# A change to a kernel

A Trainium2 kernel in raw Bass. Each change is traced through the code before it is run; then its result is given, and at the end why.

## The inputs

From the reference program:

~~~python
kernel_name = 'mk_prb_d1_jaxref_r8_73d949'
_drawn_inputs = setup_inputs
def setup_inputs(seed: int=0):
    np.random.seed(seed)
    _w = jnp.asarray
    def _L0_attn_setup():
        import jax, jax.numpy as jnp
        import numpy as np
        from math import sqrt
        ROPE_BASE = 6000.0
        def _rope_tables(seq_len, rope_dim, dtype):
            inv_freq = 1.0 / ROPE_BASE ** (jnp.arange(0, rope_dim, 2, dtype=jnp.float32) / rope_dim)
            t = jnp.arange(seq_len, dtype=jnp.float32)
            freqs = jnp.outer(t, inv_freq)
            emb = jnp.concatenate([freqs, freqs], axis=-1)
            return (jnp.cos(emb).astype(dtype), jnp.sin(emb).astype(dtype))
        def _rotate_half(x):
            x1, x2 = jnp.split(x, 2, axis=-1)
            return jnp.concatenate([-x2, x1], axis=-1)
        key = jax.random.key(seed)
        k1, k2, k3 = jax.random.split(key, 3)
        B, S, D = (2, 256, 128)
        H, DK = (16, 64)
        x = jax.random.normal(k1, (B, S, D), dtype=jnp.float32)
        W_qkv = jax.random.normal(k2, (3, H, DK, D), dtype=jnp.float32) * 0.02
        W_o = jax.random.normal(k3, (D, H * DK), dtype=jnp.float32) * 0.02
        return {'x': x, 'W_qkv': W_qkv, 'W_o': W_o}
    _L0_attn_in = _L0_attn_setup()
    def _L0_ffn_setup():
        import jax, jax.numpy as jnp
        import numpy as np
        TOP_K = 2
        key = jax.random.key(seed)
        ks = jax.random.split(key, 5)
        B, T, D, F, E = (2, 256, 128, 512, 8)
        x = jax.random.normal(ks[0], (B, T, D), dtype=jnp.float32)
        router_w = jax.random.normal(ks[1], (D, E + 1), dtype=jnp.float32) * 0.02
        router_b = jax.random.normal(ks[2], (E + 1,), dtype=jnp.float32) * 0.02
        w1 = jax.random.normal(ks[3], (E, D, F), dtype=jnp.float32) * 0.02
        w2 = jax.random.normal(ks[4], (E, F, D), dtype=jnp.float32) * 0.02
        return {'x': x, 'router_w': router_w, 'router_b': router_b, 'w1': w1, 'w2': w2}
    _L0_ffn_in = _L0_ffn_setup()
    _d = {'L0_attn_x': _L0_attn_in['x'], 'L0_attn_W_qkv': _L0_attn_in['W_qkv'], 'L0_attn_W_o': _L0_attn_in['W_o'], 'L0_ffn_router_w': _L0_ffn_in['router_w'], 'L0_ffn_router_b': _L0_ffn_in['router_b'], 'L0_ffn_w1': _L0_ffn_in['w1'], 'L0_ffn_w2': _L0_ffn_in['w2']}
    _x0 = _d['L0_attn_x']
    _d['L0_attn_x'] = jax.random.normal(jax.random.fold_in(jax.random.key(seed), 1), (32, 256, 128), dtype=_x0.dtype)
    del _x0
    return _d
def setup_inputs(seed=0):
    import zlib
    import numpy as np
    out = dict(_drawn_inputs(seed))
    spreads = {}
    factors = {'L0_ffn_router_b': 4.64,
     'L0_ffn_w1': 5.693,
     'L0_ffn_w2': 5.602,
     'L0_attn_W_qkv': 2.808,
     'L0_attn_W_o': 2.831}
    for name, (base, spread) in spreads.items():
        noise = np.random.default_rng([zlib.crc32(name.encode()), seed]).standard_normal(out[name].shape)
        drawn = base * np.exp(spread * noise) if base else spread * noise
        out[name] = jnp.asarray(drawn.astype(out[name].dtype))
    for name, factor in factors.items():
        out[name] = (out[name] * factor).astype(out[name].dtype)
    return out
~~~

## The kernel

This version passes the check below. Parts that the changes do not touch are left out, as marked.

~~~python
from contextlib import ExitStack
import concourse.bass as bass
from concourse import mybir
F32 = mybir.dt.float32
F16 = mybir.dt.float16
I16 = mybir.dt.int16
I32 = mybir.dt.int32
ALU = mybir.AluOpType
ACT = mybir.ActivationFunctionType
AX = mybir.AxisListType
P = 128
B, SEQ, D = 32, 256, 128
H, DK = 16, 64
ROPE = DK // 2
E, F = 8, 512
NT = B * SEQ // P
TPS = SEQ // P
GRP = 4
NG = H // GRP
FB = F // P
TOP = 2
MID = B // 2
PER = NT // MID
EARLY = 4
ET = 2 * P
MAX_T = NT * P // ET
TILES = TOP * NT * P // ET + E
SPARE = P
ROWS = SPARE + TILES * ET
BODY = 4
BITS = E.bit_length() - 1
BACKS = 4
LC = 16
NL = NT // LC
LQ = LC // 4
W_SCALE = 64.0
UNSCALE = 1.0 / W_SCALE
EPS = 1e-5
MASKED = 3.0e38
PW = P + 2 * P
PROLOGUE = [("rest", 0), ("rest", 1), ("rope", 0), ("rope", 1), ("rest", 2), ("rest", 3), ("rope", 2), ("rope", 3),
            ("v_low", 0), ("v_low", 1)]
PAIRS = H // 2
OPENERS = ((0, "rope", 0), (0, "rest", 0), (1, "rope", 1), (1, "rest", 1), (2, "v_high", 0), (2, "rest", 2),
           (3, "rope", 2), (3, "v_high", 1), (4, "rope", 3), (4, "rest", 3))
USUAL = ((0, "rope", 1), (0, "rest", 2), (1, "rope", 2), (1, "rest", 3), (2, "rope", 3), (2, "v_high", 0),
         (4, "v_high", 1))
AHEAD = ((5, "rest", 0), (6, "rope", 0), (7, "rest", 1))
OUTPUT_OF = {0: (5, 1), 1: (3, 2)}
LAST_OUTPUT = 6
VALUES = ((6, "v_low", 0), (7, "v_low", 1))
PJ_BANKS = 2
ROPES = 4
STACKED = 16
LO_HI = ((1, 0), (0, 1), (0, 0))
MIX_AT = 3
EARLY_AT = ((), (0, 1), (2, 3), (), (), (), (), ())
T_LAG, PV_LAG, OUT_LAG, INV_LAG, SPLIT_LAG, BACK_LAG = 1, 2, 2, 3, 4, 2
DVE_TURNED = (2, 4, 6, 8)
QUAD = 4
OUTPUTS = 3
SUMS = 2 * QUAD
OPENING, FORMER, TURN, REOPEN, LATTER, FINAL = range(6)
FILLS = (OPENING, REOPEN)
# ... lines 65 to 77 left out
UNITS = [(None, None, kind, j, 0) for kind, j in PROLOGUE]
# ... lines 79 to 84 left out
def sent_into(tile, n):
    return n if tile >= PER else 0
def attention_and_experts(nc, x, wqk, wvo, rw, rb, experts, tables, sorted_x, sorted_y, out):
    with ExitStack() as ctx:
        def sb(name, shape, dt):
            return ctx.enter_context(nc.sbuf_tensor(name, shape, dt))
        def sem(name):
            return ctx.enter_context(nc.semaphore(name))
# ... lines 93 to 111 left out
        ident = sb("ident", [P, P], F32)
# ... lines 113 to 119 left out
        def view(at, words, dt=F32):
            v = arena[:, at:at + words]
            return v if dt == F32 else v.bitcast(dt)
        STACK0, V, ROT, W, STACK1, PART, OT0, OT1, TURNED, ROPED, MASKS = (
            n * 1024 for n in (0, 4, 6, 7, 11, 15, 19, 21, 23, 24, 25))
# ... lines 125 to 133 left out
        names, at = {}, STACK1 + 3712
# ... lines 135 to 147 left out
        v_sb = view(V, 2048).rearrange("p (t n) -> p t n", t=TPS)
# ... lines 149 to 151 left out
        by_cos, by_sin = (view(TURNED + i * 512, 512).rearrange("p (c t) -> p c t", c=2) for i in range(2))
        roped = [view(ROPED + i * 512, 512).rearrange("p (c t) -> p c t", c=2) for i in range(2)]
        probs = sb("probs", [P, 4, PW], F32)
        masked = view(MASKS, 4 * PW).rearrange("p (i n) -> p i n", i=4)
        probsT = sb("probsT", [P, 4, PW], F32)
        half, variance, squares, skip = (probsT[:, 0, i * NT:(i + 1) * NT] for i in range(4))
        neg_max = sb("neg_max", [P, 4, TPS], F32)
        total = sb("total", [P, SUMS, TPS], F32)
        inv_total = sb("inv_total", [P, SUMS, TPS], F32)
        inv_parts = sb("inv_parts", [P, 2, SUMS, TPS], F16)
        ident_h = sb("ident_h", [P, P], F16)
        o_whole = sb("o_whole", [P, OUTPUTS, SEQ], F32)
        rot_q, rot_k = (view(ROT + i * 512, 2 * SEQ).rearrange("p (f t) -> p f t", f=2) for i in range(2))
        causal = sb("causal", [P, 2 * P], F32)
        raw_e = [view((OT0 if e < EARLY else PART) + e % EARLY * 2 * F, 2 * F) for e in range(E)]
        w_all = view(W, E * 2 * F, F16).rearrange("p (e l k f) -> p e l k f", e=E, l=2, k=2)
# ... lines 168 to 175 left out
        ys = [stage[:, 2 * i:2 * i + 2, :] for i in range(2)]
        bank = [ctx.enter_context(nc.psum_tensor(f"bank{i}", [P, 512], F32)) for i in range(8)]
        PJ, SC, TP = bank[0:2], bank[2:4], bank[4:6]
        PV = [b[:, 0:SEQ] for b in bank[6:8]]
        INV = [b[:, SEQ:2 * SEQ] for b in bank[6:8]]
        LG = bank[6:8]
        XB, HB, YB = bank[0:2], bank[2:6], bank[6:8]
        x_in = [sem(f"x_in{i}") for i in range(NL)]
# ... lines 184 to 186 left out
        zeroed, made = sem("zeroed"), sem("made")
# ... lines 188 to 200 left out
        k_stacked = [sem(f"k_stacked{r}") for r in range(GRP)]
        s_ready, s_masked, exp_done, inv_done, t_ready, pv_done = (sem(n) for n in (
            "s_ready", "s_masked", "exp_done", "inv_done", "t_ready", "pv_done"))
        inv_hi, inv_ready, inv_turned = (sem(n) for n in ("inv_hi", "inv_ready", "inv_turned"))
        t_out = [sem("t_out_dve"), sem("t_out_act")]
        o_out, o_scaled, o_hi, o_done = sem("o_out"), sem("o_scaled"), sem("o_hi"), sem("o_done")
        y_done = sem("y_done")
        xs_in = [sem(f"xs_in{i}") for i in range(BODY)]
        xs_ready, xs_high, xs_done = (sem(n) for n in ("xs_ready", "xs_high", "xs_done"))
# ... lines 210 to 212 left out
        gathered = [sem(f"gathered{i}") for i in range(BACKS)]
        combined, stored = sem("combined"), sem("stored")
        block = ctx.enter_context(nc.Block())
        MADE = 6
        ZEROED = 3 + E + 1 + 3
        sorted_x2 = nc.dram_tensor("sorted_x2_dram", (ROWS, D), F32, kind="Internal").ap()
        x_tiles = x.rearrange("b (t p) d -> p (b t) d", p=P)
# ... lines 220 to 224 left out
        WQK = [(4 * unit + c, head_rows(unit, c)) for unit in range(4) for c in range(4)]
        def by_head(w):
            return w.rearrange("p (r g n) -> p r g n", r=GRP, g=2)
        def evicted(b, s):
            before = sum(1 for turned in DVE_TURNED if turned <= s)
            return (t_out[0], 4 * b + before) if s in DVE_TURNED else (t_out[1], 12 * b + s + 1 - before)
        def past(b, p, lag):
            return (b, p - lag) if p >= lag else None if b in (0, MID) else (b - 1, p - lag + PAIRS)
        def former_samples(body):
            body(0, 0, OPENING)
            for b in range(1, MID - 1):
                body(b, b % 2, FORMER)
            body(MID - 1, 1, TURN)
# ... lines 238 to 241 left out
            body(B - 1, 1, FINAL)
        def units_at(b, p):
            return [(kind, j, of, u, PJ[u % PJ_BANKS]) for u, (at, period, kind, j, of) in enumerate(UNITS) if (at, period) == (b, p)]
        def due(b, p, lag):
            then = past(b, p, lag)
            return units_at(*then) if then else []
        def parts(kind, j):
# ... lines 249 to 255 left out
        def bank_free(u):
            _, _, kind, j, of = UNITS[u - PJ_BANKS]
            return read_out(kind, j, of)
        @block.sync
        def _(sp):
# ... lines 261 to 274 left out
            def load_expert(e):
                sp.dma_start(raw_e[e], experts[:, e * 2 * F:(e + 1) * 2 * F]).then_inc(raw_in[e], 16)
# ... lines 277 to 279 left out
            def stack_q(n, parity):
                sp.wait_ge(rest_lo, 4 * n + 2)
                sp.wait_ge(q_rope_lo, 2 * n + 2)
                for r in range(GRP):
                    stack(q_part, q_stack[parity], q_stacked, r)
            def stack_k(n, parity):
                sp.wait_ge(rest_lo, 4 * n + 4)
                sp.wait_ge(k_rope_lo, 2 * n + 2)
                for r in range(GRP):
                    stack(k_part, k_stack[parity], k_stacked, r)
            stack_q(0, 0)
            stack_k(0, 0)
            sp.wait_ge(split, 3)
            for e in range(EARLY):
                load_expert(e)
            clear(sorted_x2, cleared_second)
            def sample(b, parity, at):
                if at == OPENING:
                    sp.wait_ge(owned, 1)
                if at != FINAL:
                    stack_q(b + 1, 1 - parity)
                    stack_k(b + 1, 1 - parity)
                if at == TURN:
                    for r in range(GRP):
                        sp.wait_ge(q_stacked[r], STACKED * (b + 2))
                        sp.wait_ge(k_stacked[r], STACKED * (b + 2))
                    for e in range(EARLY, E):
                        load_expert(e)
                if at in (REOPEN, LATTER, FINAL):
                    store_former(b)
                if b >= MID + 2:
                    store_own(b - 2)
            def store_former(b):
                u = b - MID
                sp.wait_ge(combined, TOP * PER * u + TOP * TPS)
                tiles_at = slice(TPS * u, TPS * u + TPS) if isinstance(u, int) else bass.ds(TPS * u, TPS)
                sp.dma_start(out_tiles[:, tiles_at, :], acc[:, tiles_at, :]).then_inc(stored, 16)
            def store_own(b):
                sp.wait_ge(y_done, TPS * b + TPS)
                tiles_at = slice(TPS * b, TPS * b + TPS) if isinstance(b, int) else bass.ds(TPS * b, TPS)
                sp.dma_start(out_tiles[:, tiles_at, :], acc[:, tiles_at, :]).then_inc(stored, 16)
            former_samples(sample)
            def load(i, k):
                at = SPARE + i * ET
                for rows, to in ((sorted_x, xs), (sorted_x2, xs_second)):
                    tile = rows[at:at + ET, :] if isinstance(i, int) else rows[bass.ds(at, ET), :]
                    sp.dma_start(to[k], tile.rearrange("(k p) d -> p k d", p=P)).then_inc(xs_in[k], 16)
            for n in range(TOP):
                sp.wait_ge(sent[n], 16 * sends_until(n, NT, 0))
            sp.wait_ge(exp_done, H * MID)
            sp.wait_ge(y_done, TPS * (MID - 1))
            for i in range(BODY):
                load(i, i)
            def body(n, last):
                for k in range(BODY):
                    i = BODY * n + k
                    if not last:
                        sp.wait_ge(xs_ready, i + 1)
                        load(i + BODY, k)
                    sp.wait_ge(y2_done, i + 1)
                    at = SPARE + i * ET
                    rows = sorted_y[at:at + ET, :] if isinstance(i, int) else sorted_y[bass.ds(at, ET), :]
                    sp.dma_start(rows.rearrange("(k p) d -> p k d", p=P), ys[k % 2]).then_inc(ys_out[k % 2], 16)
            with sp.Fori(0, TILES // BODY - 1) as n:
                body(n, False)
# ... lines 345 to 350 left out
        def _(pool):
# ... lines 352 to 359 left out
            nc.gpsimd.memset(causal[:], 0.0).then_inc(zeroed, 1)
            nc.gpsimd.memset(half, -0.5).then_inc(zeroed, 1)
            for e in range(E + 1):
                nc.gpsimd.memset(rank[:, e:e + 1], float(E + 1 - e)).then_inc(zeroed, 1)
            nc.gpsimd.memset(below, 1.0).then_inc(zeroed, 1)
            nc.gpsimd.memset(ones, 1.0).then_inc(zeroed, 1)
            nc.gpsimd.memset(zero_rows, 0.0).then_inc(zeroed, 1)
            pool.wait_ge(zeroed, ZEROED)
            nc.gpsimd.affine_select(out=ident[:], in_=ident[:], compare_op=ALU.not_equal, fill=1.0, base=0,
                                    pattern=[[-1, P]], channel_multiplier=1).then_inc(made, 1)
            nc.gpsimd.affine_select(out=causal[:, P:2 * P], in_=causal[:, P:2 * P], compare_op=ALU.is_ge,
                                    fill=MASKED, base=0, pattern=[[-1, P]], channel_multiplier=1).then_inc(made, 1)
            nc.gpsimd.affine_select(out=below, in_=below, compare_op=ALU.is_gt, fill=0.0, base=0,
                                    pattern=[[1, P]], channel_multiplier=-1).then_inc(made, 1)
            nc.gpsimd.iota(lane_i[:], pattern=[[0, 1]], base=0, channel_multiplier=1).then_inc(made, 1)
            nc.gpsimd.iota(grid_i, pattern=[[1, TILES]], base=0, channel_multiplier=0).then_inc(made, 1)
            pool.wait_ge(made, MADE - 1)
            nc.gpsimd.tensor_copy(ident_h[:], ident[:]).then_inc(made, 1)
            for i in range(NL):
                ts = slice(i * LC, (i + 1) * LC)
                pool.wait_ge(var_done, i + 1)
                nc.gpsimd.tensor_tensor(rstd[:, ts], variance[:, ts], half[:, ts], ALU.pow).then_inc(rstd_done, 1)
            def rope_add(j, m):
                if j >= 2:
                    pool.wait_ge(q_rope_lo, 2 * m + j - 1)
                elif not (isinstance(m, int) and m == 0):
                    pool.wait_ge(k_rope_lo, 2 * m + j - 1)
                pool.wait_ge(turn_done, ROPES * m + j + 1)
                r = roped[j % 2]
                nc.gpsimd.tensor_tensor(r[:, 0, :], by_cos[:, 0, :], by_sin[:, 1, :], ALU.subtract)
                nc.gpsimd.tensor_tensor(r[:, 1, :], by_cos[:, 1, :], by_sin[:, 0, :], ALU.add).then_inc(rope_sum, 1)
            for j in range(ROPES):
                rope_add(j, 0)
# ... lines 393 to 450 left out
            def sample(b, parity, at):
                for p in range(PAIRS):
                    then = past(b, p, SPLIT_LAG)
                    if then:
                        o_split(8 * then[0] + then[1], then[1], then[0] % 2)
                    for kind, j, of, u, psum in due(b, p, 2):
                        if kind == "rope" and j < 2:
                            q_rope_low(j, of)
                    if b < MID:
                        if p % TOP == 0:
                            normalise_row(b, p // TOP)
                        send(b, p)
                    else:
                        gather(b, p)
                    for kind, j, of, u, psum in units_at(b, p):
                        if kind == "rope":
                            rope_add(j, of)
                    if p == MIX_AT:
                        if b >= MID:
                            mix(b)
                        elif b > 0:
                            mix(b - 1)
            def rest_of(b):
                if b == MID - 1:
                    mix(b)
                for p in range(PAIRS - SPLIT_LAG, PAIRS):
                    o_split(8 * b + p, p, b % 2)
# ... lines 478 to 486 left out
        def _(act):
# ... lines 488 to 533 left out
            for n, (kind, j) in enumerate(PROLOGUE):
# ... lines 535 to 540 left out
                if n == 1:
                    act.wait_ge(logits_done, 1)
                    nc.scalar.activation(prob, logit, ACT.Exp).then_inc(exp_logits, 1)
            def split_high(e):
                act.wait_ge(raw_in[e], 16)
                nc.scalar.activation(w_hi[:, e, :, :], raw_e[e].rearrange("p (k f) -> p k f", k=2),
                                     ACT.Copy, scale=W_SCALE).then_inc(raw_hi, 1)
            for e in range(EARLY):
                split_high(e)
            def t_evict(G, s):
                act.wait_ge(t_ready, G + 1)
                if not (isinstance(G, int) and G < 4):
                    act.wait_ge(pv_done, G - 3)
                nc.scalar.activation(probsT[:, s % 4, :], TP[s % 2][:, 0:PW], ACT.Copy).then_inc(t_out[1], 1)
            def o_copy(J, j):
                act.wait_ge(inv_turned, J + 1)
                if J >= OUTPUTS:
                    act.wait_ge(o_done, J - OUTPUTS + 1)
                nc.scalar.activation(o_whole[:, J % OUTPUTS, :], PV[j % 2], ACT.Copy).then_inc(o_out, 1)
            def exps(b, s, at_first):
                G = 16 * b + s
                act.wait_ge(s_masked, G + 1)
                if not (at_first and s < 4):
                    act.wait_ge(t_ready, G - 3)
                if not (at_first and s < SUMS) and s % QUAD == 0:
                    act.wait_ge(inv_done, G // QUAD - 1)
                for t, (at, w) in enumerate(((0, P), (P, 2 * P))):
                    last = nc.scalar.activation(probs[:, s % 4, at:at + w], masked[:, s % 4, at:at + w], ACT.Exp,
                                                bias=neg_max[:, s % 4, t:t + 1], scale=-1.0,
                                                accum_out=total[:, s % SUMS, t:t + 1])
                last.then_inc(exp_done, 1)
            def sample(b, parity, at):
                for p in range(PAIRS):
                    turned(past(b, p, OUT_LAG))
                    then = past(b, p, INV_LAG)
                    if then:
                        o_copy(8 * then[0] + then[1], then[1])
                    for s in (2 * p, 2 * p + 1):
                        exps(b, s, at == OPENING)
                    for kind, j, of, u, psum in units_at(b, p):
                        if kind == "rest":
                            rest_high(j, u, psum, of, True)
                        elif kind in ("v_low", "v_high"):
                            v_copy(kind, j, u, psum, 16 * of - 8 if kind == "v_low" else None if at == OPENING else 16 * of)
                    for kind, j, of, u, psum in due(b, p, 1):
                        if kind == "rope":
                            rope_high(j, of)
            def turned(then):
                if then:
                    for s in (2 * then[1], 2 * then[1] + 1):
                        if s not in DVE_TURNED:
                            t_evict(16 * then[0] + s, s % 4)
            def rest_of(b, at):
                turned((b, 6))
                o_copy(8 * b + 5, 5)
                turned((b, 7))
                o_copy(8 * b + 6, 6)
                if at == TURN:
                    split_high(EARLY)
                o_copy(8 * b + 7, 7)
                if at == TURN:
                    for e in range(EARLY + 1, E):
                        split_high(e)
            former_samples(sample)
            rest_of(MID - 1, TURN)
            nc.scalar.activation(warm[:], rstd[:, 0:1], ACT.Gelu)
            def xs_part(i, k):
                act.wait_ge(xs_ready, i + 1)
                if not (isinstance(i, int) and i < 2):
                    act.wait_ge(h_ready, 2 * i - 2)
                nc.scalar.activation(xs_hi[k % 2], XB[k % 2][:, 0:ET], ACT.Copy).then_inc(xs_high, 1)
            def output(i, k, first):
                act.wait_ge(y2_ready, i + 1)
                if not first:
                    act.wait_ge(ys_out[k % 2], 16 * (i // 2) if isinstance(i, int) else 8 * (i - k % 2))
                nc.scalar.activation(ys[k % 2].rearrange("p k d -> p (k d)"), YB[k % 2][:, 0:ET], ACT.Copy).then_inc(y2_done, 1)
            def body(n, first, last):
                for k in range(BODY):
                    i = BODY * n + k
                    if not (last and k == BODY - 1):
                        xs_part(i + 1, k + 1)
                    for j in range(2):
                        act.wait_ge(h_ready, 2 * i + j + 1)
                        if not (first and k < 2):
                            act.wait_ge(h_lo, 2 * i + j - 3)
                        nc.scalar.activation(hid[k % 2 * 2 + j], HB[k % 2 * 2 + j][:], ACT.Gelu, scale=UNSCALE).then_inc(h_gelu, 1)
                    act.wait_ge(h_gelu, 2 * i + 2)
                    if not (first and k < 2):
                        act.wait_ge(y2_ready, i - 1)
                    nc.scalar.activation(hid_hi[k % 2][:, 2:4, :].rearrange("p f t -> p (f t)"), hid[k % 2 * 2 + 1],
                                         ACT.Copy).then_inc(h_hi_act, 1)
                    if not (first and k == 0):
                        output(i - 1, (k - 1) % BODY, first and k <= 2)
# ... lines 634 to 643 left out
        def _(dve):
# ... lines 645 to 823 left out
            router_mix()
            def masks(b, s):
                dve.wait_ge(s_ready, 8 * b + s // 2 + 1)
                if not (b == 0 and s < 4):
                    dve.wait_ge(exp_done, 16 * b + s - 2)
                for i in range(2):
                    for t, (at, w) in enumerate(((0, P), (P, 2 * P))):
                        last = nc.vector.tensor_tensor_reduce(
                            out=masked[:, (s + i) % 4, at:at + w], in0=SC[i][:, at:at + w], in1=causal[:, 2 * P - w:2 * P],
                            scale=1.0, scalar=MASKED, op0=ALU.add, op1=ALU.min, accum_out=neg_max[:, (s + i) % 4, t:t + 1])
                    last.then_inc(s_masked, 1)
            def invert(N, n):
                dve.wait_ge(exp_done, QUAD * N + QUAD)
                of = slice(n % 2 * QUAD, n % 2 * QUAD + QUAD)
                inv, hi, lo = inv_total[:, of, :], inv_parts[:, 0, of, :], inv_parts[:, 1, of, :]
                nc.vector.reciprocal(inv, total[:, of, :]).then_inc(inv_done, 1)
                if N >= 2:
                    dve.wait_ge(inv_turned, 2 * N - 2)
                dve.wait_ge(inv_done, N + 1)
                nc.vector.scalar_tensor_tensor(hi, inv, W_SCALE, inv, ALU.mult, ALU.max).then_inc(inv_hi, 1)
                dve.wait_ge(inv_hi, N + 1)
                nc.vector.scalar_tensor_tensor(lo, inv, W_SCALE, hi, ALU.mult, ALU.subtract).then_inc(inv_ready, 1)
            def t_evict(G, s):
                dve.wait_ge(t_ready, G + 1)
                if not (isinstance(G, int) and G < 4):
                    dve.wait_ge(pv_done, G - 3)
                nc.vector.tensor_copy(probsT[:, s % 4, :], TP[s % 2][:, 0:PW]).then_inc(t_out[0], 1)
            def o_scale(J, j):
                dve.wait_ge(o_out, J + 1)
                dve.wait_ge(inv_turned, J + 1)
                whole = o_whole[:, J % OUTPUTS, :]
                nc.vector.scalar_tensor_tensor(whole, INV[j % 2], UNSCALE, whole, ALU.mult, ALU.mult).then_inc(o_scaled, 1)
            def y_add(b, t, u, psum, former):
                if former:
                    dve.wait_ge(mixed, b + 1)
                else:
                    dve.wait_ge(combined, TOP * PER * (b - MID) + TOP * PER)
                dve.wait_ge(pj_ready, u + 1)
                a = row(acc, b * TPS + t)
                nc.vector.scalar_tensor_tensor(a, psum[:, 0:D], UNSCALE, a, ALU.mult, ALU.add).then_inc(y_done, 1)
            def split_low(e):
                low(w_lo[:, e, :, :].rearrange("p k f -> p (k f)"), raw_e[e],
                    w_hi[:, e, :, :].rearrange("p k f -> p (k f)"), 4 + e).then_inc(split, 1)
            def turned(then):
                if then:
                    for s in (2 * then[1], 2 * then[1] + 1):
                        if s in DVE_TURNED:
                            t_evict(16 * then[0] + s, s % 4)
            def sample(b, parity, at):
                for p in range(PAIRS):
                    turned(past(b, p, OUT_LAG))
                    for kind, j, of, u, psum in due(b, p, 1):
                        if kind == "rest":
                            rest_low(j, psum, of)
                    masks(b, 2 * p)
                    if at == OPENING and p == 0:
                        tile_experts()
                    for e in EARLY_AT[p] if at == OPENING else ():
                        split_low(e)
                    then = past(b, p, 2)
                    if then and p % 2 == 0:
                        invert(4 * then[0] + then[1] // 2, then[1] // 2)
                    for kind, j, of, u, psum in units_at(b, p):
                        if kind == "rope":
                            turn(j, u, psum, of)
                    then = past(b, p, INV_LAG)
                    if then:
                        o_scale(8 * then[0] + then[1], then[1])
                    for kind, j, of, u, psum in due(b, p, 2):
                        if kind == "rope" and j >= 2:
                            rope_low(j, of)
                    then = past(b, p, BACK_LAG)
                    if then and b >= MID:
                        combine(*then)
                    for kind, j, of, u, psum in units_at(b, p):
                        if kind == "y":
                            y_add(of, j, u, psum, at in (FORMER, TURN))
            def rest_of(b, at):
                o_scale(8 * b + 5, 5)
                invert(4 * b + 3, 3)
                o_scale(8 * b + 6, 6)
                if at != TURN:
                    for k in range(PAIRS - BACK_LAG, PAIRS):
                        combine(b, k)
                o_scale(8 * b + 7, 7)
                if at == TURN:
                    for e in range(EARLY, E - TPS):
                        split_low(e)
                for kind, j, of, u, psum in units_at(b, PAIRS):
                    y_add(b, j, u, psum, at == TURN)
                    if at == TURN:
                        split_low(E - TPS + j)
            former_samples(sample)
            rest_of(MID - 1, TURN)
            dve.wait_ge(y_done, TPS * MID)
            def xs_part(i, k):
                dve.wait_ge(xs_high, i + 1)
# ... lines 921 to 936 left out
            def body(n, first, last):
                for k in range(BODY):
                    i = BODY * n + k
                    if not (last and k == BODY - 1):
                        xs_part(i + 1, k + 1)
                    hidden_parts(i, k, first)
# ... lines 943 to 950 left out
        def _(pe):
# ... lines 952 to 977 left out
            def unit(kind, j, b, parity, dst, free):
                if free is not None:
                    pe.wait_ge(*free)
                if kind == "y":
                    pe.wait_ge(o_done, 8 * b + 8)
                    for g in range(8):
                        last = split3(dst[:, 0:D], ot_hi[parity][:, g, j * P:(j + 1) * P], ot_lo[parity][:, g, j * P:(j + 1) * P],
                                      wo_hi[:, g, :], wo_lo[:, g, :], start=(g == 0), stop=(g == 7))
                elif kind in ("v_low", "v_high"):
                    ts = bass.ds(b * SEQ + j * P, P)
                    at = 0 if kind == "v_low" else 512
                    last = split3(dst[:], xnT_hi[:, ts], xnT_lo[:, ts], wv_hi[:, at:at + 512], wv_lo[:, at:at + 512])
                else:
                    ts = bass.ds(b * SEQ, SEQ)
                    first_g = 4 * j + (0 if kind == "rope" else 2)
                    for i, g in enumerate((first_g, first_g + 1)):
                        last = split3(dst[:, i * SEQ:(i + 1) * SEQ], wqk_hi[:, g, :], wqk_lo[:, g, :],
                                      xnT_hi[:, ts], xnT_lo[:, ts])
                last.then_inc(pj_ready, 1)
# ... lines 997 to 1014 left out
                            last = mm(SC[h][:, at:at + w], q_stack[parity][rows, r, ql, u, qs], k_stack[parity][rows, r, kl, u, 0:w],
                                      start=(n == 0), stop=(n == 2))
                last.then_inc(s_ready, 1)
            def transposes(b, p, at_first):
                for s in (2 * p, 2 * p + 1):
                    pe.wait_ge(exp_done, 16 * b + s + 1)
                    if not (at_first and p == 0):
                        pe.wait_ge(*(evicted(b, s - 2) if p else evicted(b - 1, s - 2 + H)))
                    for k in range(3):
                        last = nc.tensor.transpose(TP[s % 2][:, k * P:(k + 1) * P], probs[:, s % 4, k * P:(k + 1) * P], ident[:])
                    last.then_inc(t_ready, 1)
            def turn_sums(b, j):
                if j % 2 == 0:
                    pe.wait_ge(inv_ready, 4 * b + j // 2 + 1)
                for t in range(TPS):
                    for l in range(2):
                        for i in range(2):
                            of = inv_parts[:, l, 2 * j % SUMS + i, t:t + 1].broadcast_to([P, DK])
                            last = mm(INV[j % 2][64 * i:64 * i + 64, t * P:(t + 1) * P], of, ident_h[:], start=(l == 0), stop=(l == 1))
                last.then_inc(inv_turned, 1)
            def attend(b, j, at):
                if j % 4 == 0:
                    pe.wait_ge(v_ready, 4 * b + (2 if j == 0 else 4))
                if at == REOPEN and j == 0:
                    pe.wait_ge(y2_done, TILES)
                if not (at == OPENING and j < 2):
                    pe.wait_ge(o_scaled, 8 * b + j - 1)
                for i in range(2):
                    s = 2 * j + i
                    pe.wait_ge(*evicted(b, s))
                    rows = slice(64 * i, 64 * i + 64)
                    vs = slice(s * DK, (s + 1) * DK)
                    mm(PV[j % 2][rows, :], v_sb[:, 0, vs], probsT[:, s % 4, 0:SEQ], start=True, stop=False)
                    mm(PV[j % 2][rows, P:SEQ], v_sb[:, 1, vs], probsT[:, s % 4, SEQ:PW], start=False, stop=True).then_inc(pv_done, 1)
            def sample(b, parity, at):
                for p in range(PAIRS):
                    scores(b, 2 * p, parity, at == OPENING)
                    then = past(b, p, INV_LAG)
                    if then:
                        turn_sums(*then)
                    for kind, j, of, u, psum in units_at(b, p):
                        unit(kind, j, of, of % 2, psum, bank_free(u))
                    then = past(b, p, T_LAG)
                    if then:
                        transposes(*then, then[0] == 0)
                    then = past(b, p, PV_LAG)
                    if then:
                        attend(*then, at)
            def rest_of(b, at):
                turn_sums(b, 5)
                transposes(b, 7, False)
                attend(b, 6, at)
                turn_sums(b, 6)
                attend(b, 7, at)
                turn_sums(b, 7)
                for kind, j, of, u, psum in units_at(b, PAIRS):
                    unit(kind, j, of, of % 2, psum, bank_free(u))
            former_samples(sample)
# ... lines 1073 to 1129 left out
def rotation_tables(np):
    inv = (1.0 / np.power(np.float32(6000.0), np.arange(0, ROPE, 2, dtype=np.float32) / np.float32(ROPE))).astype(np.float32)
# ... lines 1132 to 1135 left out
    one = np.tile(one, (GRP, 1))
    return np.stack([one * np.float32(-UNSCALE / 8), one * np.float32(UNSCALE)]).astype(np.float32)
def kernel(**inputs):
# ... lines 1139 to 1164 left out
    args = [nc.dram_tensor(f"{n}_dram", a.shape, F32, kind="ExternalInput").ap() for n, a in arrays.items()]
    out = nc.dram_tensor("out_dram", (B, SEQ, D), F32, kind="ExternalOutput").ap()
    sorted_x, sorted_y = (nc.dram_tensor(n, (ROWS, D), F32, kind="Internal").ap() for n in ("sorted_x_dram", "sorted_y_dram"))
# ... lines 1168 to 1171 left out
~~~

## The check

Each version is built for the chip and then run in the instruction-level simulator with its race detector on. The run must end, and the outputs must be finite and agree with the reference within bounds. A version can fail by a data race, a semaphore race, a deadlock, NaN or inf, wrong values, a read of memory that it has not written, or a refusal by the build. The simulator fills memory that was never written with NaN and refuses most reads of bytes that still belong to an earlier tile. The race detector takes semaphore waits and drains, with what follows from them, as order. Queue order serves between TensorE's matmuls and transposes, except in the row-tile case below; on another engine it does not order a compute instruction's write after an earlier compute instruction's read, whatever the distance. It also counts as data races, when nothing orders them, two engines on one PSUM bank and 32-partition quadrant, reads included; two matmuls from different row tiles of one tiling mode into one bank and quadrant; and two Pool instructions in which different Q7 cores both read or both write the same 16 partitions, the cores being counted from each operand's start partition. A wait on an engine's compute instruction covers its earlier compute instructions. Most reads of SBUF or PSUM bytes last written under another tensor's name are refused, padding included.

## Change 1, to the kernel above

~~~diff
--- before.py
+++ after.py
@@ -45,9 +45,9 @@
            (3, "rope", 2), (3, "v_high", 1), (4, "rope", 3), (4, "rest", 3))
 USUAL = ((0, "rope", 1), (0, "rest", 2), (1, "rope", 2), (1, "rest", 3), (2, "rope", 3), (2, "v_high", 0),
          (4, "v_high", 1))
-AHEAD = ((5, "rest", 0), (6, "rope", 0), (7, "rest", 1))
-OUTPUT_OF = {0: (5, 1), 1: (3, 2)}
-LAST_OUTPUT = 6
+AHEAD = ((5, "rest", 0), (5, "rope", 0), (7, "rest", 1))
+OUTPUT_OF = {0: (6, 1), 1: (3, 2)}
+LAST_OUTPUT = 7
 VALUES = ((6, "v_low", 0), (7, "v_low", 1))
 PJ_BANKS = 2
 ROPES = 4
@@ -55,10 +55,13 @@
 LO_HI = ((1, 0), (0, 1), (0, 0))
 MIX_AT = 3
 EARLY_AT = ((), (0, 1), (2, 3), (), (), (), (), ())
-T_LAG, PV_LAG, OUT_LAG, INV_LAG, SPLIT_LAG, BACK_LAG = 1, 2, 2, 3, 4, 2
-DVE_TURNED = (2, 4, 6, 8)
+T_LAG, PV_LAG, OUT_LAG, SCALE_LAG, SPLIT_LAG, BACK_LAG = 1, 2, 2, 5, 6, 2
+DVE_TURNED = (2, 6, 10, 14)
 QUAD = 4
-OUTPUTS = 3
+MASKED_SLOTS = 2
+OUTPUTS = 2
+IN_FLIGHT = 4
+SPREADS = 3
 SUMS = 2 * QUAD
 OPENING, FORMER, TURN, REOPEN, LATTER, FINAL = range(6)
 FILLS = (OPENING, REOPEN)
@@ -152,15 +155,15 @@
         by_cos, by_sin = (view(TURNED + i * 512, 512).rearrange("p (c t) -> p c t", c=2) for i in range(2))
         roped = [view(ROPED + i * 512, 512).rearrange("p (c t) -> p c t", c=2) for i in range(2)]
         probs = sb("probs", [P, 4, PW], F32)
-        masked = view(MASKS, 4 * PW).rearrange("p (i n) -> p i n", i=4)
+        masked = view(MASKS, MASKED_SLOTS * PW).rearrange("p (i n) -> p i n", i=MASKED_SLOTS)
         probsT = sb("probsT", [P, 4, PW], F32)
         half, variance, squares, skip = (probsT[:, 0, i * NT:(i + 1) * NT] for i in range(4))
         neg_max = sb("neg_max", [P, 4, TPS], F32)
         total = sb("total", [P, SUMS, TPS], F32)
-        inv_total = sb("inv_total", [P, SUMS, TPS], F32)
-        inv_parts = sb("inv_parts", [P, 2, SUMS, TPS], F16)
-        ident_h = sb("ident_h", [P, P], F16)
+        inv_total = sb("inv_total", [P, 2, TPS, QUAD], F32)
+        inv_rows = sb("inv_rows", [P, SEQ], F32)
         o_whole = sb("o_whole", [P, OUTPUTS, SEQ], F32)
+        inv_spread = [view(MASKS + MASKED_SLOTS * PW + i * SEQ, SEQ) for i in range(SPREADS)]
         rot_q, rot_k = (view(ROT + i * 512, 2 * SEQ).rearrange("p (f t) -> p f t", f=2) for i in range(2))
         causal = sb("causal", [P, 2 * P], F32)
         raw_e = [view((OT0 if e < EARLY else PART) + e % EARLY * 2 * F, 2 * F) for e in range(E)]
@@ -176,8 +179,8 @@
         ys = [stage[:, 2 * i:2 * i + 2, :] for i in range(2)]
         bank = [ctx.enter_context(nc.psum_tensor(f"bank{i}", [P, 512], F32)) for i in range(8)]
         PJ, SC, TP = bank[0:2], bank[2:4], bank[4:6]
-        PV = [b[:, 0:SEQ] for b in bank[6:8]]
-        INV = [b[:, SEQ:2 * SEQ] for b in bank[6:8]]
+        PV = [bank[6 + i % 2][:, i // 2 * SEQ:i // 2 * SEQ + SEQ] for i in range(IN_FLIGHT)]
+        ROW = [b[0:QUAD, PW:PW + P] for b in TP]
         LG = bank[6:8]
         XB, HB, YB = bank[0:2], bank[2:6], bank[6:8]
         x_in = [sem(f"x_in{i}") for i in range(NL)]
@@ -201,9 +204,10 @@
         k_stacked = [sem(f"k_stacked{r}") for r in range(GRP)]
         s_ready, s_masked, exp_done, inv_done, t_ready, pv_done = (sem(n) for n in (
             "s_ready", "s_masked", "exp_done", "inv_done", "t_ready", "pv_done"))
-        inv_hi, inv_ready, inv_turned = (sem(n) for n in ("inv_hi", "inv_ready", "inv_turned"))
+        row_turned, row_ready = sem("row_turned"), sem("row_ready")
+        inv_in = [sem(f"inv_in{i}") for i in range(SPREADS)]
         t_out = [sem("t_out_dve"), sem("t_out_act")]
-        o_out, o_scaled, o_hi, o_done = sem("o_out"), sem("o_scaled"), sem("o_hi"), sem("o_done")
+        o_scaled, o_hi, o_done = sem("o_scaled"), sem("o_hi"), sem("o_done")
         y_done = sem("y_done")
         xs_in = [sem(f"xs_in{i}") for i in range(BODY)]
         xs_ready, xs_high, xs_done = (sem(n) for n in ("xs_ready", "xs_high", "xs_done"))
@@ -213,7 +217,7 @@
         gathered = [sem(f"gathered{i}") for i in range(BACKS)]
         combined, stored = sem("combined"), sem("stored")
         block = ctx.enter_context(nc.Block())
-        MADE = 6
+        MADE = 5
         ZEROED = 3 + E + 1 + 3
         sorted_x2 = nc.dram_tensor("sorted_x2_dram", (ROWS, D), F32, kind="Internal").ap()
         x_tiles = x.rearrange("b (t p) d -> p (b t) d", p=P)
@@ -242,6 +246,11 @@
             body(B - 1, 1, FINAL)
         def units_at(b, p):
             return [(kind, j, of, u, PJ[u % PJ_BANKS]) for u, (at, period, kind, j, of) in enumerate(UNITS) if (at, period) == (b, p)]
+        def quad_beside(pair):
+            b, j = pair
+            if j % 2 == 1 or (j == 0 and b in (0, MID)):
+                return None
+            return 4 * b + j // 2 - 1
         def due(b, p, lag):
             then = past(b, p, lag)
             return units_at(*then) if then else []
@@ -293,12 +302,28 @@
             for e in range(EARLY):
                 load_expert(e)
             clear(sorted_x2, cleared_second)
+            def spread_inverses(N):
+                sp.wait_ge(row_ready, TPS * (N + 1))
+                for i in range(2):
+                    J = 2 * N + i
+                    if J >= SPREADS:
+                        sp.wait_ge(o_scaled, J - SPREADS + 1)
+                    for h in range(2):
+                        row = inv_rows[2 * i + h:2 * i + h + 1, :]
+                        sp.dma_start(inv_spread[J % SPREADS][h * DK:(h + 1) * DK, :], row.broadcast_to([DK, SEQ])
+                                     ).then_inc(inv_in[J % SPREADS], 16)
             def sample(b, parity, at):
                 if at == OPENING:
                     sp.wait_ge(owned, 1)
+                if at not in (OPENING, REOPEN):
+                    spread_inverses(4 * b - 2)
+                    spread_inverses(4 * b - 1)
                 if at != FINAL:
                     stack_q(b + 1, 1 - parity)
+                spread_inverses(4 * b)
+                if at != FINAL:
                     stack_k(b + 1, 1 - parity)
+                spread_inverses(4 * b + 1)
                 if at == TURN:
                     for r in range(GRP):
                         sp.wait_ge(q_stacked[r], STACKED * (b + 2))
@@ -309,6 +334,9 @@
                     store_former(b)
                 if b >= MID + 2:
                     store_own(b - 2)
+                if at in (TURN, FINAL):
+                    spread_inverses(4 * b + 2)
+                    spread_inverses(4 * b + 3)
             def store_former(b):
                 u = b - MID
                 sp.wait_ge(combined, TOP * PER * u + TOP * TPS)
@@ -329,6 +357,8 @@
             sp.wait_ge(exp_done, H * MID)
             sp.wait_ge(y_done, TPS * (MID - 1))
             for i in range(BODY):
+                if i == BODY - 1:
+                    sp.wait_ge(o_scaled, PAIRS * MID)
                 load(i, i)
             def body(n, last):
                 for k in range(BODY):
@@ -373,8 +403,6 @@
                                     pattern=[[1, P]], channel_multiplier=-1).then_inc(made, 1)
             nc.gpsimd.iota(lane_i[:], pattern=[[0, 1]], base=0, channel_multiplier=1).then_inc(made, 1)
             nc.gpsimd.iota(grid_i, pattern=[[1, TILES]], base=0, channel_multiplier=0).then_inc(made, 1)
-            pool.wait_ge(made, MADE - 1)
-            nc.gpsimd.tensor_copy(ident_h[:], ident[:]).then_inc(made, 1)
             for i in range(NL):
                 ts = slice(i * LC, (i + 1) * LC)
                 pool.wait_ge(var_done, i + 1)
@@ -552,11 +580,12 @@
                 if not (isinstance(G, int) and G < 4):
                     act.wait_ge(pv_done, G - 3)
                 nc.scalar.activation(probsT[:, s % 4, :], TP[s % 2][:, 0:PW], ACT.Copy).then_inc(t_out[1], 1)
-            def o_copy(J, j):
-                act.wait_ge(inv_turned, J + 1)
-                if J >= OUTPUTS:
-                    act.wait_ge(o_done, J - OUTPUTS + 1)
-                nc.scalar.activation(o_whole[:, J % OUTPUTS, :], PV[j % 2], ACT.Copy).then_inc(o_out, 1)
+            def row_copy(N, t):
+                act.wait_ge(row_turned, TPS * N + t + 1)
+                if t == 0 and N >= 1:
+                    for J in (2 * N - 2, 2 * N - 1):
+                        act.wait_ge(inv_in[J % SPREADS], 32 * (J // SPREADS + 1))
+                nc.scalar.activation(inv_rows[0:QUAD, t * P:(t + 1) * P], ROW[t], ACT.Copy).then_inc(row_ready, 1)
             def exps(b, s, at_first):
                 G = 16 * b + s
                 act.wait_ge(s_masked, G + 1)
@@ -565,16 +594,13 @@
                 if not (at_first and s < SUMS) and s % QUAD == 0:
                     act.wait_ge(inv_done, G // QUAD - 1)
                 for t, (at, w) in enumerate(((0, P), (P, 2 * P))):
-                    last = nc.scalar.activation(probs[:, s % 4, at:at + w], masked[:, s % 4, at:at + w], ACT.Exp,
+                    last = nc.scalar.activation(probs[:, s % 4, at:at + w], masked[:, s % MASKED_SLOTS, at:at + w], ACT.Exp,
                                                 bias=neg_max[:, s % 4, t:t + 1], scale=-1.0,
                                                 accum_out=total[:, s % SUMS, t:t + 1])
                 last.then_inc(exp_done, 1)
             def sample(b, parity, at):
                 for p in range(PAIRS):
                     turned(past(b, p, OUT_LAG))
-                    then = past(b, p, INV_LAG)
-                    if then:
-                        o_copy(8 * then[0] + then[1], then[1])
                     for s in (2 * p, 2 * p + 1):
                         exps(b, s, at == OPENING)
                     for kind, j, of, u, psum in units_at(b, p):
@@ -587,19 +613,19 @@
                             rope_high(j, of)
             def turned(then):
                 if then:
+                    quad = quad_beside(then)
                     for s in (2 * then[1], 2 * then[1] + 1):
+                        if quad is not None:
+                            row_copy(quad, s % 2)
                         if s not in DVE_TURNED:
                             t_evict(16 * then[0] + s, s % 4)
             def rest_of(b, at):
                 turned((b, 6))
-                o_copy(8 * b + 5, 5)
                 turned((b, 7))
-                o_copy(8 * b + 6, 6)
+                for t in range(TPS):
+                    row_copy(4 * b + 3, t)
                 if at == TURN:
-                    split_high(EARLY)
-                o_copy(8 * b + 7, 7)
-                if at == TURN:
-                    for e in range(EARLY + 1, E):
+                    for e in range(EARLY, E):
                         split_high(e)
             former_samples(sample)
             rest_of(MID - 1, TURN)
@@ -824,35 +850,33 @@
             router_mix()
             def masks(b, s):
                 dve.wait_ge(s_ready, 8 * b + s // 2 + 1)
-                if not (b == 0 and s < 4):
-                    dve.wait_ge(exp_done, 16 * b + s - 2)
+                if not (b == 0 and s < MASKED_SLOTS):
+                    dve.wait_ge(exp_done, 16 * b + s)
                 for i in range(2):
                     for t, (at, w) in enumerate(((0, P), (P, 2 * P))):
                         last = nc.vector.tensor_tensor_reduce(
-                            out=masked[:, (s + i) % 4, at:at + w], in0=SC[i][:, at:at + w], in1=causal[:, 2 * P - w:2 * P],
+                            out=masked[:, i, at:at + w], in0=SC[i][:, at:at + w], in1=causal[:, 2 * P - w:2 * P],
                             scale=1.0, scalar=MASKED, op0=ALU.add, op1=ALU.min, accum_out=neg_max[:, (s + i) % 4, t:t + 1])
                     last.then_inc(s_masked, 1)
             def invert(N, n):
                 dve.wait_ge(exp_done, QUAD * N + QUAD)
                 of = slice(n % 2 * QUAD, n % 2 * QUAD + QUAD)
-                inv, hi, lo = inv_total[:, of, :], inv_parts[:, 0, of, :], inv_parts[:, 1, of, :]
-                nc.vector.reciprocal(inv, total[:, of, :]).then_inc(inv_done, 1)
                 if N >= 2:
-                    dve.wait_ge(inv_turned, 2 * N - 2)
-                dve.wait_ge(inv_done, N + 1)
-                nc.vector.scalar_tensor_tensor(hi, inv, W_SCALE, inv, ALU.mult, ALU.max).then_inc(inv_hi, 1)
-                dve.wait_ge(inv_hi, N + 1)
-                nc.vector.scalar_tensor_tensor(lo, inv, W_SCALE, hi, ALU.mult, ALU.subtract).then_inc(inv_ready, 1)
+                    dve.wait_ge(row_turned, TPS * (N - 1))
+                nc.vector.reciprocal(inv_total[:, N % 2, :, :].rearrange("p t h -> p h t"), total[:, of, :]).then_inc(inv_done, 1)
             def t_evict(G, s):
                 dve.wait_ge(t_ready, G + 1)
                 if not (isinstance(G, int) and G < 4):
                     dve.wait_ge(pv_done, G - 3)
                 nc.vector.tensor_copy(probsT[:, s % 4, :], TP[s % 2][:, 0:PW]).then_inc(t_out[0], 1)
             def o_scale(J, j):
-                dve.wait_ge(o_out, J + 1)
-                dve.wait_ge(inv_turned, J + 1)
-                whole = o_whole[:, J % OUTPUTS, :]
-                nc.vector.scalar_tensor_tensor(whole, INV[j % 2], UNSCALE, whole, ALU.mult, ALU.mult).then_inc(o_scaled, 1)
+                last_pair = PAIRS * (MID if J < PAIRS * MID else B) - 1
+                dve.wait_ge(inv_in[J % SPREADS], 32 * (J // SPREADS + 1))
+                dve.wait_ge(pv_done, 2 * min(J + 2, last_pair) + 2)
+                if J >= OUTPUTS:
+                    dve.wait_ge(o_done, J - OUTPUTS + 1)
+                nc.vector.tensor_tensor(o_whole[:, J % OUTPUTS, :], PV[J % IN_FLIGHT], inv_spread[J % SPREADS],
+                                        ALU.mult).then_inc(o_scaled, 1)
             def y_add(b, t, u, psum, former):
                 if former:
                     dve.wait_ge(mixed, b + 1)
@@ -886,7 +910,7 @@
                     for kind, j, of, u, psum in units_at(b, p):
                         if kind == "rope":
                             turn(j, u, psum, of)
-                    then = past(b, p, INV_LAG)
+                    then = past(b, p, SCALE_LAG)
                     if then:
                         o_scale(8 * then[0] + then[1], then[1])
                     for kind, j, of, u, psum in due(b, p, 2):
@@ -899,9 +923,10 @@
                         if kind == "y":
                             y_add(of, j, u, psum, at in (FORMER, TURN))
             def rest_of(b, at):
-                o_scale(8 * b + 5, 5)
+                o_scale(8 * b + 3, 3)
                 invert(4 * b + 3, 3)
-                o_scale(8 * b + 6, 6)
+                for j in range(4, PAIRS - 1):
+                    o_scale(8 * b + j, j)
                 if at != TURN:
                     for k in range(PAIRS - BACK_LAG, PAIRS):
                         combine(b, k)
@@ -1015,6 +1040,9 @@
                             last = mm(SC[h][:, at:at + w], q_stack[parity][rows, r, ql, u, qs], k_stack[parity][rows, r, kl, u, 0:w],
                                       start=(n == 0), stop=(n == 2))
                 last.then_inc(s_ready, 1)
+            def turn_row(N, t):
+                pe.wait_ge(inv_done, N + 1)
+                nc.tensor.transpose(ROW[t], inv_total[:, N % 2, t, :], ident[:]).then_inc(row_turned, 1)
             def transposes(b, p, at_first):
                 for s in (2 * p, 2 * p + 1):
                     pe.wait_ge(exp_done, 16 * b + s + 1)
@@ -1023,35 +1051,26 @@
                     for k in range(3):
                         last = nc.tensor.transpose(TP[s % 2][:, k * P:(k + 1) * P], probs[:, s % 4, k * P:(k + 1) * P], ident[:])
                     last.then_inc(t_ready, 1)
-            def turn_sums(b, j):
-                if j % 2 == 0:
-                    pe.wait_ge(inv_ready, 4 * b + j // 2 + 1)
-                for t in range(TPS):
-                    for l in range(2):
-                        for i in range(2):
-                            of = inv_parts[:, l, 2 * j % SUMS + i, t:t + 1].broadcast_to([P, DK])
-                            last = mm(INV[j % 2][64 * i:64 * i + 64, t * P:(t + 1) * P], of, ident_h[:], start=(l == 0), stop=(l == 1))
-                last.then_inc(inv_turned, 1)
+                    quad = quad_beside((b, p))
+                    if quad is not None:
+                        turn_row(quad, s % 2)
             def attend(b, j, at):
                 if j % 4 == 0:
                     pe.wait_ge(v_ready, 4 * b + (2 if j == 0 else 4))
                 if at == REOPEN and j == 0:
                     pe.wait_ge(y2_done, TILES)
-                if not (at == OPENING and j < 2):
-                    pe.wait_ge(o_scaled, 8 * b + j - 1)
+                if not (at == OPENING and j < IN_FLIGHT):
+                    pe.wait_ge(o_scaled, 8 * b + j - IN_FLIGHT + 1)
                 for i in range(2):
                     s = 2 * j + i
                     pe.wait_ge(*evicted(b, s))
                     rows = slice(64 * i, 64 * i + 64)
                     vs = slice(s * DK, (s + 1) * DK)
-                    mm(PV[j % 2][rows, :], v_sb[:, 0, vs], probsT[:, s % 4, 0:SEQ], start=True, stop=False)
-                    mm(PV[j % 2][rows, P:SEQ], v_sb[:, 1, vs], probsT[:, s % 4, SEQ:PW], start=False, stop=True).then_inc(pv_done, 1)
+                    mm(PV[j % IN_FLIGHT][rows, :], v_sb[:, 0, vs], probsT[:, s % 4, 0:SEQ], start=True, stop=False)
+                    mm(PV[j % IN_FLIGHT][rows, P:SEQ], v_sb[:, 1, vs], probsT[:, s % 4, SEQ:PW], start=False, stop=True).then_inc(pv_done, 1)
             def sample(b, parity, at):
                 for p in range(PAIRS):
                     scores(b, 2 * p, parity, at == OPENING)
-                    then = past(b, p, INV_LAG)
-                    if then:
-                        turn_sums(*then)
                     for kind, j, of, u, psum in units_at(b, p):
                         unit(kind, j, of, of % 2, psum, bank_free(u))
                     then = past(b, p, T_LAG)
@@ -1061,12 +1080,12 @@
                     if then:
                         attend(*then, at)
             def rest_of(b, at):
-                turn_sums(b, 5)
                 transposes(b, 7, False)
                 attend(b, 6, at)
-                turn_sums(b, 6)
+                for t in range(TPS):
+                    pe.wait_ge(*evicted(b, H - TPS + t))
+                    turn_row(4 * b + 3, t)
                 attend(b, 7, at)
-                turn_sums(b, 7)
                 for kind, j, of, u, psum in units_at(b, PAIRS):
                     unit(kind, j, of, of % 2, psum, bank_free(u))
             former_samples(sample)
~~~

### Trace

1. The hunks, in order.
   - Schedule: rope 0 of `AHEAD` moves to period 5, `OUTPUT_OF[0]` to (6, 1) and `LAST_OUTPUT` to 7.
   - Constants: `SCALE_LAG` 5 replaces `INV_LAG` 3, `SPLIT_LAG` becomes 6, `DVE_TURNED` becomes (2, 6, 10, 14), `OUTPUTS` becomes 2. `MASKED_SLOTS`, `IN_FLIGHT` and `SPREADS` are new.
   - Buffers: `masked` has two slots, `inv_total` is [P, 2, TPS, QUAD], `inv_rows` and `inv_spread` are new, `inv_parts` and `ident_h` go.
   - PSUM: `PV` has four halves in banks 6 and 7; `ROW` is columns 384:512 of partitions 0:4 in the `TP` banks.
   - Semaphores: `row_turned`, `row_ready` and `inv_in` replace `inv_hi`, `inv_ready`, `inv_turned` and `o_out`. `MADE` is 5.
   - `quad_beside` is new. SP gains `spread_inverses` and a wait before the last first load. Pool loses the `ident_h` copy.
   - ACT: `row_copy` replaces `o_copy`, and `rest_of` changes. DVE: `masks`, `invert`, `o_scale` and `rest_of` change.
   - PE: `turn_row` replaces `turn_sums`; `attend` and `rest_of` change.

2. Space and `masked`. `MASKED_SLOTS * PW + SPREADS * SEQ` = 768 + 768 = 1536 words, exactly the old 4 * 384. `inv_rows` adds 1 KiB per partition, while `o_whole` gives back 1 KiB and `ident_h` 256 bytes. Does a two-slot `masked` get overwritten early? `masks(b, s)` waits `exp_done` at 16b + s, so exps through s-1 are over. Closed by `dve.wait_ge(exp_done, 16 * b + s)`.

3. `PV` banks. Pairs J and J+2 share a bank. Can `o_scale(J)` read while PE writes that bank? It waits `pv_done` at 2 * (J+2) + 2, so J+2 is finished. The next writer, J+4, waits `o_scaled` at J+1. For J = 0, the read falls between pair 2 and pair 4. The PSUM page of the Trainium skill says a `first_mm` matmul clears bits of the whole bank but not data, and each pair's groups finish before the next pair's begin, so the idle half survives. `min(J + 2, last_pair)` handles J = 126 and 127. No conflict.

4. `ROW` in the `TP` banks. `turn_row` comes after `last.then_inc(t_ready, 1)` and writes quadrant 0 of the bank that an evictor may now read. Is this a bank conflict? `quad_beside` answers only for even pairs: s = 0, 1, 4, 5, 8, 9, 12, 13. None is in `DVE_TURNED`, so ACT evicts all of them. ACT runs `row_copy(quad, s % 2)` first, which waits `row_turned`, and only then `t_evict`. The following `transposes` wait `evicted(b, s - 2)`, an ACT count that covers the `row_copy`. Ordered.
   In `rest_of`, `row_copy(4 * b + 3, t)` follows the last evictions. `transposes(MID, 0)` waits `exp_done` for sample 16, which ACT produces after those copies.

5. The inverses. The reciprocal writes [P, t, h] through a view with the shape of `total[:, of, :]`. The transpose of [128, 4] gives [4, 128], as `ROW[t]` holds. Pair 2N+i uses rows 2i and 2i+1, one per 64 partitions. `inv_in[J % 3]` receives 32 per pair, and the refill for J waits `o_scaled` at J-2, that is after `o_scale(J-3)` has consumed its count. `inv_rows` is rewritten only after both pairs' DMAs of N-1 have landed. `inv_total[N % 2]` is rewritten after `row_turned` reaches 2 * (N-1). The values agree with the old formula, where W_SCALE and UNSCALE cancelled.

6. SP ordering in a middle sample, b = 1. `spread_inverses(2)` needs `row_ready` 6: quad 2 is turned beside pair (0, 6) at PE period 7 and copied by ACT at period 0 of sample 1. `spread_inverses(3)` needs quad 3, beside (1, 0), copied at period 2; its J = 7 needs `o_scaled` 5, i.e. pair 4, scaled at period 1. Then `stack_q(2)`. `spread_inverses(4)` needs quad 4, copied at period 4, and `o_scaled` 7, pair 6, scaled at period 3. `spread_inverses(5)` needs quad 5 at period 6 and pair 8's scaling at period 5. The printed waits show no cycle here. The unit order in the left-out lines and the bodies of `o_split` and `stack` are not judged.

7. `DVE_TURNED` now holds 14. Who evicts it in each sample? DVE evicts s in `turned(past(b, p, OUT_LAG))`, with `OUT_LAG` = 2. Pair 1 (s = 2) is evicted at p = 3, pair 3 (s = 6) at p = 5, pair 5 (s = 10) at p = 7. Pair 7 (s = 14) falls at p = 9, which is period 1 of the next sample. For b = 0, sample 1 with p = 1 gives `past` = (0, 7), and `t_evict(14, 2)` runs. The same holds through b = 14, evicted in sample 15.

8. The last former sample, b = MID - 1 = 15. Sample 16 follows it, but `past(16, 1, 2)` returns None, since `if b in (0, MID)`. So s = 14 of sample 15 has to be evicted in `rest_of(15, TURN)`. ACT's version calls `turned((b, 7))`, yet that skips s = 14 through `if s not in DVE_TURNED`. DVE's `rest_of` after the change holds `o_scale(8 * b + 3, 3)`, `invert`, `o_scale` for j = 4 to 6, the combines when not TURN, `o_scale(8 * b + 7, 7)`, the `split_low` calls and `y_add`. It holds no `turned` and no `t_evict`. With the old (2, 4, 6, 8), the last DVE eviction was pair 4 at p = 6, so none was needed there.

9. The count. After samples 0 to 15, DVE has added to `t_out[0]`: four per sample for b = 0 to 14, which is 60, and three for b = 15, giving 63. `evicted(15, 14)` is `(t_out[0], 4 * 15 + 4)` = 64. PE's `rest_of` reaches `pe.wait_ge(*evicted(b, H - TPS + t))` with t = 0, which is s = 14, and waits for 64. `attend(b, 7, at)` would wait for the same count.

10. Can DVE get past to a later `t_evict`? After sample 15 it runs `o_scale(123)`, `invert(63)`, then `o_scale(124)`. `o_scale(125)` waits `pv_done` at 2 * 127 + 2 = 256, which needs `attend(15, 7)`. PE is stuck before that, so DVE stops too. Even without this, DVE must later meet `dve.wait_ge(y_done, TPS * MID)` before sample 16, and the last output unit on PE waits `o_done` for pair 7. ACT stops at `row_copy(63, 0)`, waiting for `row_turned`. SP stops at `spread_inverses(63)`, whose `row_ready` never comes.

11. Weighing. The bank sharing in steps 3 and 4 was the most suspect access, and printed waits order it. The missing eviction of s = 14 in the TURN tail is certain on every schedule and involves only printed lines; the FINAL tail has the same gap at b = 31. Nothing traced earlier in samples 0 to 15 shows a race or a bad read. The forecast is a deadlock, with PE waiting for `t_out[0]` 64 while it stands at 63.

Verdict before the run: it deadlocks (chance of passing: 3 in 100).

### Result

The version was refused by the build.

~~~text
ValueError: Cannot broadcast partition dimension for SBTensorHandle or PSumTensorHandle
  line 349, in _: former_samples(sample)
  line 238, in former_samples: body(0, 0, OPENING)
  line 323, in sample: spread_inverses(4 * b)
  line 313, in spread_inverses: sp.dma_start(inv_spread[J % SPREADS][h * DK:(h + 1) * DK, :], row.broadcast_to([DK, SEQ])
~~~

## Trying a fix

The message says that the build refuses to broadcast the partition dimension of an on-chip tensor. Its last line is the `dma_start` in `spread_inverses`, reached from `spread_inverses(4 * b)` of the opening sample, N = 0. Change 1 wrote `row = inv_rows[2 * i + h:2 * i + h + 1, :]`, one SBUF partition, and `row.broadcast_to([DK, SEQ])`, which repeats it over 64. A repair has to give each half of `inv_spread` one row without such a view. A copy of the four rows in DRAM may be read 64 times, provided that its write has landed before the reads. This keeps the slots and counts of `inv_in`. No other printed broadcast of this kind remains. The build error also hid what steps 7 to 9 found: `rest_of` on DVE never evicts s = 14, so `t_out[0]` stops at 63 of 64. `turned((b, 7))` supplies it for b = 15 and for the final tail.

~~~diff
--- before.py
+++ after.py
@@ -206,4 +206,5 @@
             "s_ready", "s_masked", "exp_done", "inv_done", "t_ready", "pv_done"))
         row_turned, row_ready = sem("row_turned"), sem("row_ready")
+        rows_out = sem("rows_out")
         inv_in = [sem(f"inv_in{i}") for i in range(SPREADS)]
         t_out = [sem("t_out_dve"), sem("t_out_act")]
@@ -221,4 +222,5 @@
         ZEROED = 3 + E + 1 + 3
         sorted_x2 = nc.dram_tensor("sorted_x2_dram", (ROWS, D), F32, kind="Internal").ap()
+        inv_dram = nc.dram_tensor("inv_rows_dram", (QUAD, SEQ), F32, kind="Internal").ap()
         x_tiles = x.rearrange("b (t p) d -> p (b t) d", p=P)
         out_tiles = out.rearrange("b (t p) d -> p (b t) d", p=P)
@@ -305,4 +307,6 @@
             def spread_inverses(N):
                 sp.wait_ge(row_ready, TPS * (N + 1))
+                sp.dma_start(inv_dram, inv_rows[0:QUAD, :]).then_inc(rows_out, 16)
+                sp.wait_ge(rows_out, 16 * (N + 1))
                 for i in range(2):
                     J = 2 * N + i
@@ -310,5 +314,5 @@
                         sp.wait_ge(o_scaled, J - SPREADS + 1)
                     for h in range(2):
-                        row = inv_rows[2 * i + h:2 * i + h + 1, :]
+                        row = inv_dram[2 * i + h:2 * i + h + 1, :]
                         sp.dma_start(inv_spread[J % SPREADS][h * DK:(h + 1) * DK, :], row.broadcast_to([DK, SEQ])
                                      ).then_inc(inv_in[J % SPREADS], 16)
@@ -924,4 +928,5 @@
                             y_add(of, j, u, psum, at in (FORMER, TURN))
             def rest_of(b, at):
+                turned((b, 7))
                 o_scale(8 * b + 3, 3)
                 invert(4 * b + 3, 3)
~~~

The DRAM row takes the repeated read, and `rows_out` orders it after the copy. One DRAM buffer suffices: `row_copy` of the next quad waits both pairs' `inv_in`, so earlier reads have landed before `row_ready` lets SP write again. The tail eviction needs only `transposes(b, 7)` and `pv_done` 252 for b = 15, both reachable, and brings `t_out[0]` to 64. The main risks are left-out lines: unit order, `o_split`, and other users of the arena at `MASKS`. Chance of passing: 70 in 100.

The patched version passed the check.

The run confirms the two parts together, not on a chip; neither part was tested alone. That the final tail also calls `rest_of` on DVE rests on left-out lines. The patch cures both faults for the check. It gives up the direct SBUF transfer: each quad adds a DRAM copy, and SP waits for it before issuing the spreads. The forecast's "`pv_done` 252" is not the count waited for: with G = 254, `dve.wait_ge(pv_done, G - 3)` waits for 251; pair 125 brings it to 252.

## Why change 1 failed

The leading dimension of an SBUF access pattern is the partition dimension, and the builder refuses to enlarge it by a broadcast; the rule comes from its own message. Before the change, `inv_parts` was broadcast with P left at P.

The second fault has its own rule: a count can be reached only if enough increments are issued to make it up. An eviction that `OUT_LAG` puts past the last period of a half needs a call in `rest_of`, since `past` returns None for the first periods of sample MID, and no sample follows the last one. The old `DVE_TURNED` ended at 8, within the sample.

On a chip. The build refuses this version, so no program exists and nothing reaches a chip.

The trace in hindsight. Step 5 left out a check. Its counts of `inv_in` and of the row refills hold, but it never tested whether `row.broadcast_to([DK, SEQ])` is a legal operand, though it is a new expression on a new buffer. The shapes were printed: `inv_rows` is `[P, SEQ]` in SBUF, the slice has one partition, and the target has 64. The SBUF page of the Trainium skill says that a compute operand's partitions come from dim 0, stepping exactly one row; that hinted at the question, though the refusal itself is the builder's.

Step 11 therefore forecast a deadlock where a build refusal precedes it. The deadlock of steps 7 to 10 follows from the printed counts, and the patched version does not have it, since it adds `turned((b, 7))`; no run shows the hang itself.

To carry over. When a change adds a broadcast of an on-chip tensor, check which dimension `broadcast_to` enlarges: this builder refuses the partition dimension of an SBUF or PSUM tensor. Check such operands before tracing semaphores, because a build refusal comes before any hang.
